# A change to a kernel

A Trainium2 kernel in raw Bass. Each change is traced through the code before it is run; then its result is given, and at the end why.

## The inputs

From the reference program:

~~~python
kernel_name = 'mk_cond_resid_d2_seqx_r8_5cfb20'
~~~

The reference program's inputs, by name, type and shape:

~~~text
x: float32 [32, 32, 256]
itok_B_0_7: int32 [32]
L0_cond_weights: float32 [8, 32, 32]
L1_cond_Wg: float32 [256, 1024]
L1_cond_Wu: float32 [256, 1024]
L1_cond_Wd: float32 [1024, 256]
L1_cond_Ag: float32 [8, 256, 16]
L1_cond_Bg: float32 [8, 16, 1024]
L1_cond_Au: float32 [8, 256, 16]
L1_cond_Bu: float32 [8, 16, 1024]
L1_cond_Ad: float32 [8, 1024, 16]
L1_cond_Bd: float32 [8, 16, 256]
~~~

## The kernel

This version passes the check below.

~~~python
from contextlib import ExitStack
import concourse.bass as bass
from concourse import mybir
F32 = mybir.dt.float32
F32R = mybir.dt.float32r
I32 = mybir.dt.int32
ALU = mybir.AluOpType
ACT = mybir.ActivationFunctionType
AX = mybir.AxisListType
ENG = mybir.EngineType
def cond_resid_kernel(nc, x, idx, w0, Wg, Wu, Wd, A_in, B_all, A_down, out):
    S, C, D = x.shape
    N, R2, BW = B_all.shape
    R = R2 // 2
    I = Wg.shape[1]
    P = 128
    SG = P // C
    G = S // SG
    K = D // P
    CH = 512
    NC = I // CH
    T = CH // P
    KK = NC * T
    Q = G * NC
    LR = SG * R
    WX = 2 * LR + D
    assert 2 * LR == P and SG * C == P and 2 * R == C and BW == 2 * I + D
    with ExitStack() as ctx:
        def sb(name, shape, dt=F32):
            return ctx.enter_context(nc.sbuf_tensor(name, shape, dt))
        def sem(name):
            return ctx.enter_context(nc.semaphore(name))
        def bank(name):
            return ctx.enter_context(nc.psum_tensor(name, [P, 512], F32))
        idx_i = sb("idx_i", [P, S], I32)
        idx_f = sb("idx_f", [P, G, SG])
        own = sb("own", [P, 2 * SG])
        idx_own = sb("idx_own", [P, G])
        n_row = sb("n_row", [P, N])
        act_warm = sb("act_warm", [P, 1])
        onehot = sb("onehot", [P, G, N])
        idx_sel = sb("idx_sel", [P, G, SG])
        ident = sb("ident", [P, P])
        w0_rep = sb("w0_rep", [P, C, N])
        w0_own = sb("w0_own", [P, G, C])
        w0_diag = sb("w0_diag", [P, G, SG, C])
        x_sb = sb("x_sb", [P, G, D])
        x1 = sb("x1", [P, G, K, P])
        xT = sb("xT", [P, G, 4, P])
        xs_hi = sb("xs_hi", [P, 2, 4, P], F32R)
        xs_lo = sb("xs_lo", [P, 2, 4, P], F32R)
        a_raw = sb("a_raw", [P, 2, N, K, R])
        a_grp = sb("a_grp", [P, 2, K, 2, SG, R])
        xa = sb("xa", [P, 2, 2, SG, 2, R])
        w_raw = sb("w_raw", [P, NC, 2, K, CH])
        w_hi = sb("w_hi", [P, 2, K, I], F32R)
        w_lo = sb("w_lo", [P, 2, K, I], F32R)
        row = sb("row", [P, 1], I32)
        row_bit = sb("row_bit", [P, 1], I32)
        is_lo = sb("is_lo", [P, 1])
        sign_lo = sb("sign_lo", [P, 1])
        b_raw = sb("b_raw", [P, 2, 2 * I])
        bd_raw = sb("bd_raw", [P, 2, D])
        b_grp = sb("b_grp", [P, 2, 2 * I], F32R)
        bd_grp = sb("bd_grp", [P, 2, D], F32R)
        ad_raw = sb("ad_raw", [P, N, KK, R])
        ad_hl = sb("ad_hl", [P, N, 2, KK, R], F32R)
        wd_raw = sb("wd_raw", [P, NC, T, D])
        wdx = sb("wdx", [P, 2, KK, WX], F32R)
        sg = sb("sg", [P, 2, CH])
        h = sb("h", [P, 2, T, P])
        hT_hi = sb("hT_hi", [P, 2, T, P], F32R)
        hT_lo = sb("hT_lo", [P, 2, T, P], F32R)
        xd = sb("xd", [P, SG, 2, R])
        xd_hi = sb("xd_hi", [P, P], F32R)
        xd_lo = sb("xd_lo", [P, P], F32R)
        out_sb = sb("out_sb", [P, 2, D])
        w0_prod = sg
        gate_ps = [bank(f"gate_ps{i}") for i in range(2)]
        up_ps = [bank(f"up_ps{i}") for i in range(2)]
        y_ps = [bank(f"y_ps{i}") for i in range(2)]
        hT_ps = bank("hT_ps")
        xdT_ps = bank("xdT_ps")
        l0_ps, x1T_ps, a_ps, xaT_ps = gate_ps, up_ps, y_ps, [hT_ps, xdT_ps]
        idx_in = sem("idx_in")
        w0_in = sem("w0_in")
        x_in = [sem(f"x_in{i}") for i in range(G // 2)]
        a_in = sem("a_in")
        wg_in = [sem(f"wg_in{c}") for c in range(NC)]
        wu_in = [sem(f"wu_in{c}") for c in range(NC)]
        ad_in = sem("ad_in")
        wd_in = sem("wd_in")
        b_raw_in = [sem(f"b_raw_in{i}") for i in range(2)]
        bd_raw_in = [sem(f"bd_raw_in{i}") for i in range(2)]
        b_gate_hi_ready = sem("b_gate_hi_ready")
        b_gate_ready = sem("b_gate_ready")
        b_up_hi_ready = sem("b_up_hi_ready")
        b_up_ready = sem("b_up_ready")
        bd_hi_ready = sem("bd_hi_ready")
        bd_grp_ready = sem("bd_grp_ready")
        row_ready = sem("row_ready")
        consts_ready = sem("consts_ready")
        out_sent = [sem(f"out_sent{i}") for i in range(2)]
        dve_step = sem("dve_step")
        ident_step = sem("ident_step")
        ident_ready = sem("ident_ready")
        n_row_ready = sem("n_row_ready")
        diag_zeroed = sem("diag_zeroed")
        w0_own_ready = sem("w0_own_ready")
        diag_ready = sem("diag_ready")
        l0_done = sem("l0_done")
        x1_ready = sem("x1_ready")
        x1T_done = sem("x1T_done")
        x1T_ready = sem("x1T_ready")
        a_grp_ready = sem("a_grp_ready")
        a_done = sem("a_done")
        xa_ready = sem("xa_ready")
        xaT_done = sem("xaT_done")
        xaT_ready = sem("xaT_ready")
        split_hi = sem("split_hi")
        split_lo = sem("split_lo")
        xs_hi_ready = sem("xs_hi_ready")
        xs_lo_ready = sem("xs_lo_ready")
        ad_grp_ready = sem("ad_grp_ready")
        gate_done = sem("gate_done")
        up_done = sem("up_done")
        silu_ready = sem("silu_ready")
        h_ready = sem("h_ready")
        hT_done = sem("hT_done")
        hT_hi_ready = sem("hT_hi_ready")
        hT_lo_ready = sem("hT_lo_ready")
        down_done = sem("down_done")
        xd_ready = sem("xd_ready")
        xdT_done = sem("xdT_done")
        xd_hi_ready = sem("xd_hi_ready")
        xd_lo_ready = sem("xd_lo_ready")
        y_done = sem("y_done")
        out_ready = sem("out_ready")
        def w_chunk(mat, c, arrived):
            cols = slice(c * CH, (c + 1) * CH)
            return (w_raw[:, c, mat], w_hi[:, mat, :, cols], w_lo[:, mat, :, cols], (arrived, 16))
        WD = slice(LR, LR + D)
        splits = [
            w_chunk(0, 0, wg_in[0]),
            w_chunk(1, 0, wu_in[0]),
            w_chunk(0, 1, wg_in[1]),
            w_chunk(1, 1, wu_in[1]),
            (ad_raw[:], ad_hl[:, :, 0], ad_hl[:, :, 1], (ad_in, 16)),
            (wd_raw[:, 0], wdx[:, 0, 0:T, WD], wdx[:, 1, 0:T, WD], (wd_in, 16)),
            (wd_raw[:, 1], wdx[:, 0, T:KK, WD], wdx[:, 1, T:KK, WD], (wd_in, 16)),
        ]
        W_SPLIT, AD_SPLIT, WD_SPLIT = {(0, 0): 1, (1, 0): 2, (0, 1): 3, (1, 1): 4}, 5, (6, 7)
        SPLIT_AT = {5: [0], 6: [1], 9: [2], 10: [3, 4]}
        STEPS = G + 3
        B_AT, XS_AT = 7, 8
        def by_tile(ap):
            return ap.rearrange("q (p k) -> q k p", k=K)
        def rank_cols(g):
            return slice(0, LR) if g % 2 == 0 else slice(D, D + LR)
        def out_cols(g):
            return slice(LR, LR + D) if g % 2 == 0 else slice(0, D)
        tok = x.rearrange("(g s) c d -> (s c) g d", g=G)
        out_tok = out.rearrange("(g s) c d -> g (s c) d", g=G)
        block = ctx.enter_context(nc.Block())
        def load_x(eng, i):
            eng.dma_start(x_sb[:, 2 * i:2 * i + 2], tok[:, 2 * i:2 * i + 2]).then_inc(x_in[i], 16)
        def load_w(eng, c):
            for m, (W, arrived) in enumerate(((Wg, wg_in), (Wu, wu_in))):
                eng.dma_start(w_raw[:, c, m], W.rearrange("(p k) i -> p k i", k=K)[:, :, c * CH:(c + 1) * CH]
                              ).then_inc(arrived[c], 16)
        @block.sync
        def _(sp):
            sp.dma_start(idx_i[:], idx.partition_broadcast(P)).then_inc(idx_in, 16)
            sp.dma_start(w0_rep[:], w0).then_inc(w0_in, 16)
            for i in range(2, G // 2):
                load_x(sp, i)
            load_w(sp, 0)
            sp.wait_ge(idx_in, 16)
            def gather_b(g):
                _, ns = nc.values_load_multi_w_load_instructions(
                    idx_i[0:1, SG * g:SG * (g + 1)], engines=[ENG.SP], min_val=0, max_val=N - 1,
                    skip_runtime_bounds_check_because="adapter indices are 0..N-1")
                if g >= 2:
                    sp.wait_ge(b_up_ready, g - 1)
                for s in range(SG):
                    rows = B_all[bass.ds(ns[s], 1), :, 0:2 * I].rearrange("a r i -> (a r) i")
                    sp.dma_start(b_raw[s * C:(s + 1) * C, g % 2], rows).then_inc(b_raw_in[g % 2], 16)
                if g == 0:
                    load_w(sp, 1)
                    sp.dma_start(ad_raw[:], A_down).then_inc(ad_in, 16)
                    sp.dma_start(wd_raw[:].rearrange("p c t d -> p c (t d)"),
                                 Wd.rearrange("(c p t) d -> p c (t d)", c=NC, t=T)).then_inc(wd_in, 16)
                if g >= 2:
                    sp.wait_ge(bd_grp_ready, g - 1)
                for s in range(SG):
                    rows = B_all[bass.ds(ns[s], 1), :, 2 * I:BW].rearrange("a r i -> (a r) i")
                    sp.dma_start(bd_raw[s * C:(s + 1) * C, g % 2], rows).then_inc(bd_raw_in[g % 2], 16)
            def store(g):
                sp.wait_ge(out_ready, g + 1)
                sp.dma_start(out_tok[g], out_sb[:, g % 2]).then_inc(out_sent[g % 2], 16)
            gather_b(0)
            gather_b(1)
            for g in range(G):
                if g + 2 < G:
                    gather_b(g + 2)
                if g >= 2:
                    store(g - 2)
            store(G - 2)
            store(G - 1)
            for b in range(2):
                sp.wait_ge(out_sent[b], 16 * (G // 2))
        @block.gpsimd
        def _(pool):
            pool.memset(ident[:], 0.0).then_inc(ident_step, 1)
            pool.wait_ge(ident_step, 1)
            pool.affine_select(out=ident[:], in_=ident[:], compare_op=ALU.not_equal, fill=1.0, base=0,
                               pattern=[[-1, P]], channel_multiplier=1).then_inc(ident_ready, 1)
            pool.memset(w0_diag[:], 0.0).then_inc(diag_zeroed, 1)
            pool.iota(row[:], pattern=[[0, 1]], base=0, channel_multiplier=1).then_inc(row_ready, 1)
            pool.wait_ge(idx_in, 16)
            pool.wait_ge(a_in, 16)
            def adapters(g):
                _, ns = nc.values_load_multi_w_load_instructions(
                    idx_i[0:1, SG * g:SG * (g + 1)], engines=[ENG.Pool], min_val=0, max_val=N - 1,
                    skip_runtime_bounds_check_because="adapter indices are 0..N-1")
                return ns
            for g in range(G):
                ns = adapters(g)
                if g >= 2:
                    pool.wait_ge(a_done, g - 1)
                for s in range(SG):
                    last = pool.tensor_copy(
                        a_grp[:, g % 2, :, :, s, :],
                        a_raw[:, :, bass.ds(ns[s], 1), :, :].rearrange("p m a k r -> p k (m a) r"))
                last.then_inc(a_grp_ready, 1)
            pool.wait_ge(split_hi, AD_SPLIT)
            pool.wait_ge(split_lo, AD_SPLIT)
            for g in range(G):
                ns = adapters(g)
                at = 0 if g % 2 == 0 else LR + D
                if g >= 2:
                    pool.wait_ge(down_done, NC * (g - 1))
                for s in range(SG):
                    last = pool.tensor_copy(
                        wdx[:, :, :, at + s * R:at + (s + 1) * R].rearrange("p l t r -> p (l t) r"),
                        ad_hl[:, bass.ds(ns[s], 1)].rearrange("p a l t r -> p (a l t) r"))
                last.then_inc(ad_grp_ready, 1)
        @block.scalar
        def _(act):
            load_x(act, 0)
            act.dma_start(a_raw[:], A_in).then_inc(a_in, 16)
            load_x(act, 1)
            act.wait_ge(n_row_ready, 1)
            act.activation(act_warm[:], n_row[:, 0:1], ACT.Silu)
            act.wait_ge(diag_zeroed, 1)
            for i in range(G // 2):
                act.wait_ge(w0_own_ready, i + 1)
                gs = slice(2 * i, 2 * i + 2)
                for s in range(SG):
                    rows = slice(s * C, (s + 1) * C)
                    last = act.activation(w0_diag[rows, gs, s, :], w0_own[rows, gs, :], ACT.Copy)
                last.then_inc(diag_ready, 1)
            def x1T_out(g):
                act.wait_ge(x1T_done, g + 1)
                act.activation(xT[:, g, 0:K], x1T_ps[g % 2][:, 0:K * P].rearrange("p (k t) -> p k t", k=K),
                               ACT.Copy).then_inc(x1T_ready, 1)
            def xaT_out(g):
                act.wait_ge(xaT_done, g + 1)
                act.activation(xT[:, g, K:K + 2], xaT_ps[g % 2][:, 0:2 * P].rearrange("p (m t) -> p m t", m=2),
                               ACT.Copy).then_inc(xaT_ready, 1)
            def weight_hi(i):
                raw, hi, _, (arrived, count) = splits[i]
                act.wait_ge(arrived, count)
                act.activation(hi, raw, ACT.Copy).then_inc(split_hi, 1)
            def group_hi(g):
                act.wait_ge(x1T_ready, g + 1)
                act.wait_ge(xaT_ready, g + 1)
                if g >= 2:
                    act.wait_ge(up_done, NC * (g - 1))
                act.activation(xs_hi[:, g % 2], xT[:, g], ACT.Copy).then_inc(xs_hi_ready, 1)
            def b_hi(g, mat):
                act.wait_ge(b_raw_in[g % 2], 16 * SG * (g // 2 + 1))
                if g == 0:
                    act.wait_ge(consts_ready, 2)
                if g >= 2:
                    act.wait_ge((gate_done, up_done)[mat], NC * (g - 1))
                cols = slice(mat * I, (mat + 1) * I)
                act.activation(b_grp[:, g % 2, cols], b_raw[:, g % 2, cols], ACT.Copy, scale=sign_lo[:]
                               ).then_inc((b_gate_hi_ready, b_up_hi_ready)[mat], 1)
            def bd_hi(g):
                act.wait_ge(bd_raw_in[g % 2], 16 * SG * (g // 2 + 1))
                if g >= 2:
                    act.wait_ge(y_done, g - 1)
                act.activation(bd_grp[:, g % 2], bd_raw[:, g % 2], ACT.Copy, scale=sign_lo[:]).then_inc(bd_hi_ready, 1)
            for t in range(STEPS):
                if 1 <= t <= G:
                    x1T_out(t - 1)
                if 3 <= t:
                    xaT_out(t - 3)
                if t == B_AT:
                    b_hi(0, 0)
                    b_hi(0, 1)
                if t == XS_AT:
                    group_hi(0)
                for i in SPLIT_AT.get(t, []):
                    weight_hi(i)
            def silu(q):
                act.wait_ge(gate_done, q + 1)
                if q >= 2:
                    act.wait_ge(h_ready, q - 1)
                act.activation(sg[:, q % 2], gate_ps[q % 2][:], ACT.Silu).then_inc(silu_ready, 1)
            def hidden_hi(q):
                act.wait_ge(hT_done, q + 1)
                if q >= 2:
                    act.wait_ge(down_done, q - 1)
                act.activation(hT_hi[:, q % 2], hT_ps[:].rearrange("p (t n) -> p t n", t=T),
                               ACT.Copy).then_inc(hT_hi_ready, 1)
            def rank_hi(g):
                act.wait_ge(xdT_done, g + 1)
                if g >= 1:
                    act.wait_ge(y_done, g)
                act.activation(xd_hi[:], xdT_ps[:, 0:P], ACT.Copy).then_inc(xd_hi_ready, 1)
            for q in range(Q + 1):
                g, c = q // NC, q % NC
                if q < Q:
                    silu(q)
                if q >= 1:
                    hidden_hi(q - 1)
                if c == 0 and g + 1 < G:
                    group_hi(g + 1)
                if c == 1 and g >= 1:
                    rank_hi(g - 1)
                if q == 0:
                    weight_hi(5)
                if q == 1:
                    weight_hi(6)
                    bd_hi(0)
                if q < Q and g + 1 < G:
                    b_hi(g + 1, c)
                if c == 1 and g + 1 < G:
                    bd_hi(g + 1)
            rank_hi(G - 1)
        @block.tensor
        def _(pe):
            def l0(g):
                if g % 2 == 0:
                    pe.wait_ge(diag_ready, g // 2 + 1)
                    pe.wait_ge(x_in[g // 2], 16)
                if g >= 2:
                    pe.wait_ge(x1_ready, g - 1)
                pe.matmul(l0_ps[g % 2][:, 0:D], w0_diag[:, g].rearrange("p s c -> p (s c)"), x_sb[:, g],
                          start=True, stop=True).then_inc(l0_done, 1)
            def x1_turn(g):
                if g == 0:
                    pe.wait_ge(ident_ready, 1)
                pe.wait_ge(x1_ready, g + 1)
                if g >= 2:
                    pe.wait_ge(x1T_ready, g - 1)
                for k in range(K):
                    mm = pe.transpose(x1T_ps[g % 2][:, k * P:(k + 1) * P], x1[:, g, k], ident[:])
                mm.then_inc(x1T_done, 1)
            def rank_in(g):
                pe.wait_ge(x1T_ready, g + 1)
                pe.wait_ge(a_grp_ready, g + 1)
                if g >= 2:
                    pe.wait_ge(xa_ready, g - 1)
                for k in range(K):
                    mm = pe.matmul(a_ps[g % 2][:, 0:2 * LR], xT[:, g, k],
                                   a_grp[:, g % 2, k].rearrange("p m s r -> p (m s r)"),
                                   start=(k == 0), stop=(k == K - 1))
                mm.then_inc(a_done, 1)
            def xa_turn(g):
                pe.wait_ge(xa_ready, g + 1)
                if g >= 2:
                    pe.wait_ge(xaT_ready, g - 1)
                for m in range(2):
                    mm = pe.transpose(xaT_ps[g % 2][:, m * P:(m + 1) * P],
                                      xa[:, g % 2, m].rearrange("p s l r -> p (s l r)"), ident[:])
                mm.then_inc(xaT_done, 1)
            for t in range(STEPS):
                if t < G:
                    l0(t)
                if 1 <= t <= G:
                    x1_turn(t - 1)
                if 2 <= t <= G + 1:
                    rank_in(t - 2)
                if 3 <= t:
                    xa_turn(t - 3)
            def half_mlp(q, mat, ps, done):
                g, c = q // NC, q % NC
                cols = slice(c * CH, (c + 1) * CH)
                b = g % 2
                if g == 0:
                    pe.wait_ge(split_hi, W_SPLIT[mat, c])
                    pe.wait_ge(split_lo, W_SPLIT[mat, c])
                for k in range(K):
                    pe.matmul(ps, xs_hi[:, b, k], w_hi[:, mat, k, cols], start=(k == 0), stop=False)
                    pe.matmul(ps, xs_hi[:, b, k], w_lo[:, mat, k, cols], start=False, stop=False)
                    pe.matmul(ps, xs_lo[:, b, k], w_hi[:, mat, k, cols], start=False, stop=False)
                if c == 0 and mat == 0:
                    pe.wait_ge(b_gate_ready, g + 1)
                if c == 0 and mat == 1:
                    pe.wait_ge(b_up_ready, g + 1)
                rows = b_grp[:, b, mat * I + c * CH:mat * I + (c + 1) * CH]
                pe.matmul(ps, xs_hi[:, b, K + mat], rows, start=False, stop=False)
                pe.matmul(ps, xs_lo[:, b, K + mat], rows, start=False, stop=True).then_inc(done, 1)
            def gate(q):
                g, c = q // NC, q % NC
                if c == 0:
                    pe.wait_ge(xs_hi_ready, g + 1)
                    pe.wait_ge(xs_lo_ready, g + 1)
                if q >= 2:
                    pe.wait_ge(silu_ready, q - 1)
                half_mlp(q, 0, gate_ps[q % 2][:], gate_done)
            def up(q):
                if q >= 2:
                    pe.wait_ge(h_ready, q - 1)
                half_mlp(q, 1, up_ps[q % 2][:], up_done)
            def hidden_turn(q):
                pe.wait_ge(h_ready, q + 1)
                if q == 0:
                    pe.wait_ge(xaT_ready, G)
                else:
                    pe.wait_ge(hT_hi_ready, q)
                    pe.wait_ge(hT_lo_ready, q)
                for t in range(T):
                    mm = pe.transpose(hT_ps[:, t * P:(t + 1) * P], h[:, q % 2, t], ident[:])
                mm.then_inc(hT_done, 1)
            def down(q):
                g, c = q // NC, q % NC
                if c == 0:
                    pe.wait_ge(ad_grp_ready, g + 1)
                    if g >= 2:
                        pe.wait_ge(out_ready, g - 1)
                if g == 0:
                    pe.wait_ge(split_hi, WD_SPLIT[c])
                    pe.wait_ge(split_lo, WD_SPLIT[c])
                pe.wait_ge(hT_hi_ready, q + 1)
                pe.wait_ge(hT_lo_ready, q + 1)
                at = 0 if g % 2 == 0 else LR
                ps = y_ps[g % 2][:, 0:LR + D]
                for t in range(T):
                    kk = c * T + t
                    hi, lo = (wdx[:, l, kk, at:at + LR + D] for l in range(2))
                    pe.matmul(ps, hT_hi[:, q % 2, t], hi, start=(kk == 0), stop=False)
                    pe.matmul(ps, hT_hi[:, q % 2, t], lo, start=False, stop=False)
                    mm = pe.matmul(ps, hT_lo[:, q % 2, t], hi, start=False, stop=(kk == KK - 1))
                mm.then_inc(down_done, 1)
            def rank_turn(g):
                pe.wait_ge(xd_ready, g + 1)
                if g >= 1:
                    pe.wait_ge(xd_hi_ready, g)
                    pe.wait_ge(xd_lo_ready, g)
                pe.transpose(xdT_ps[:, 0:P], xd[:].rearrange("p s l r -> p (s l r)"), ident[:]).then_inc(xdT_done, 1)
            def rank_out(g):
                pe.wait_ge(bd_grp_ready, g + 1)
                pe.wait_ge(xd_hi_ready, g + 1)
                pe.wait_ge(xd_lo_ready, g + 1)
                ps = y_ps[g % 2][:, out_cols(g)]
                pe.matmul(ps, xd_hi[:], bd_grp[:, g % 2], start=False, stop=False, skip_group_check=True)
                pe.matmul(ps, xd_lo[:], bd_grp[:, g % 2], start=False, stop=True,
                          skip_group_check=True).then_inc(y_done, 1)
            for q in range(Q + 1):
                g, c = q // NC, q % NC
                if q < Q:
                    gate(q)
                if q >= 1:
                    hidden_turn(q - 1)
                if c == 1 and g >= 1:
                    rank_turn(g - 1)
                if q < Q:
                    up(q)
                if c == 1 and g >= 1:
                    rank_out(g - 1)
                if q >= 1:
                    down(q - 1)
            rank_turn(G - 1)
            rank_out(G - 1)
        @block.vector
        def _(dve):
            steps = 0
            def chain(ins):
                nonlocal steps
                steps += 1
                ins.then_inc(dve_step, 1)
                dve.wait_ge(dve_step, steps)
            for n in range(N):
                last = dve.memset(n_row[:, n:n + 1], float(n))
            last.then_inc(n_row_ready, 1)
            chain(dve.memset(own[:], 0.0))
            for s in range(SG):
                last = dve.memset(own[s * C:(s + 1) * C, s:2 * SG:SG], 1.0)
            chain(last)
            dve.wait_ge(idx_in, 16)
            chain(dve.tensor_copy(idx_f[:].rearrange("p g s -> p (g s)"), idx_i[:]))
            own_g = own[:, 0:SG].unsqueeze(1).to_broadcast([P, G, SG])
            chain(dve.tensor_tensor(idx_sel[:], idx_f[:], own_g, ALU.mult))
            chain(dve.tensor_reduce(idx_own[:], idx_sel[:], AX.X, ALU.add))
            chain(dve.tensor_tensor(onehot[:], idx_own[:].unsqueeze(2).to_broadcast([P, G, N]),
                                    n_row[:].unsqueeze(1).to_broadcast([P, G, N]), ALU.is_equal))
            dve.wait_ge(row_ready, 1)
            chain(dve.tensor_scalar(row_bit[:], row[:], R, None, ALU.bitwise_and))
            dve.tensor_scalar(is_lo[:], row_bit[:], 1.0 / R, None, ALU.mult).then_inc(consts_ready, 1)
            dve.tensor_scalar(sign_lo[:], row_bit[:], -2.0 / R, 1.0, ALU.mult, ALU.add).then_inc(consts_ready, 1)
            dve.wait_ge(w0_in, 16)
            def own_weights(i):
                prod = w0_prod[:, i % 2].rearrange("p (g c n) -> p g c n", g=2, c=C)
                if i >= 2:
                    dve.wait_ge(w0_own_ready, i - 1)
                for j in range(2):
                    last = dve.tensor_tensor(
                        prod[:, j], w0_rep[:],
                        onehot[:, 2 * i + j].unsqueeze(1).to_broadcast([P, C, N]), ALU.mult)
                chain(last)
                dve.tensor_reduce(w0_own[:, 2 * i:2 * i + 2], prod, AX.X, ALU.add).then_inc(w0_own_ready, 1)
            def x1_add(g):
                dve.wait_ge(l0_done, g + 1)
                dve.tensor_tensor(x1[:, g], by_tile(l0_ps[g % 2][:, 0:D]), by_tile(x_sb[:, g]),
                                  ALU.add).then_inc(x1_ready, 1)
            def xa_place(g):
                dve.wait_ge(a_done, g + 1)
                if g >= 2:
                    dve.wait_ge(xaT_done, g - 1)
                dve.tensor_tensor(
                    xa[:, g % 2].rearrange("p m s l r -> p (m s) l r"),
                    a_ps[g % 2][:, 0:2 * LR].rearrange("p (j r) -> p j r", r=R).unsqueeze(2)
                    .to_broadcast([P, 2 * SG, 2, R]),
                    own[:].unsqueeze(2).unsqueeze(3).to_broadcast([P, 2 * SG, 2, R]), ALU.mult).then_inc(xa_ready, 1)
            def weight_lo(i):
                raw, hi, lo, _ = splits[i]
                dve.wait_ge(split_hi, i + 1)
                dve.tensor_tensor(lo, raw, hi.bitcast(F32), ALU.subtract).then_inc(split_lo, 1)
            def b_lo(g, mat):
                dve.wait_ge((b_gate_hi_ready, b_up_hi_ready)[mat], g + 1)
                rows = b_grp[:, g % 2, mat * I:(mat + 1) * I]
                dve.scalar_tensor_tensor(out=rows, in0=b_raw[:, g % 2, mat * I:(mat + 1) * I], scalar=is_lo[:],
                                         in1=rows.bitcast(F32), op0=ALU.mult, op1=ALU.add
                                         ).then_inc((b_gate_ready, b_up_ready)[mat], 1)
            def bd_lo(g):
                dve.wait_ge(bd_hi_ready, g + 1)
                dve.scalar_tensor_tensor(out=bd_grp[:, g % 2], in0=bd_raw[:, g % 2], scalar=is_lo[:],
                                         in1=bd_grp[:, g % 2].bitcast(F32), op0=ALU.mult, op1=ALU.add
                                         ).then_inc(bd_grp_ready, 1)
            def group_lo(g):
                dve.wait_ge(xs_hi_ready, g + 1)
                dve.tensor_tensor(xs_lo[:, g % 2], xT[:, g], xs_hi[:, g % 2].bitcast(F32),
                                  ALU.subtract).then_inc(xs_lo_ready, 1)
            own_weights(0)
            own_weights(1)
            for t in range(STEPS):
                if t < G:
                    x1_add(t)
                if t in (0, 2):
                    own_weights(2 + t // 2)
                if 2 <= t <= G + 1:
                    xa_place(t - 2)
                if t == B_AT:
                    b_lo(0, 0)
                    b_lo(0, 1)
                if t == XS_AT:
                    group_lo(0)
                for i in SPLIT_AT.get(t, []):
                    weight_lo(i)
            def hidden_lo(q):
                dve.wait_ge(hT_hi_ready, q + 1)
                dve.tensor_tensor(hT_lo[:, q % 2], hT_ps[:].rearrange("p (t n) -> p t n", t=T),
                                  hT_hi[:, q % 2].bitcast(F32), ALU.subtract).then_inc(hT_lo_ready, 1)
            def hidden(q):
                dve.wait_ge(silu_ready, q + 1)
                dve.wait_ge(up_done, q + 1)
                if q >= 2:
                    dve.wait_ge(hT_done, q - 1)
                dve.tensor_tensor(h[:, q % 2], up_ps[q % 2][:].rearrange("n (p t) -> n t p", t=T),
                                  sg[:, q % 2].rearrange("n (p t) -> n t p", t=T), ALU.mult).then_inc(h_ready, 1)
            def rank_place(g):
                dve.wait_ge(down_done, NC * (g + 1))
                if g >= 1:
                    dve.wait_ge(xdT_done, g)
                dve.tensor_tensor(
                    xd[:], y_ps[g % 2][:, rank_cols(g)].rearrange("p (s r) -> p s r", s=SG).unsqueeze(2)
                    .to_broadcast([P, SG, 2, R]),
                    own[:, 0:SG].unsqueeze(2).unsqueeze(3).to_broadcast([P, SG, 2, R]), ALU.mult).then_inc(xd_ready, 1)
            def rank_lo(g):
                dve.wait_ge(xd_hi_ready, g + 1)
                dve.tensor_tensor(xd_lo[:], xdT_ps[:, 0:P], xd_hi[:].bitcast(F32), ALU.subtract).then_inc(xd_lo_ready, 1)
            def final(g):
                dve.wait_ge(y_done, g + 1)
                if g >= 2:
                    dve.wait_ge(out_sent[g % 2], 16 * (g // 2))
                dve.tensor_tensor(by_tile(out_sb[:, g % 2]), by_tile(y_ps[g % 2][:, out_cols(g)]), x1[:, g],
                                  ALU.add).then_inc(out_ready, 1)
            for q in range(Q + 1):
                g, c = q // NC, q % NC
                if c == 1 and g >= 1:
                    rank_place(g - 1)
                if q >= 1:
                    hidden_lo(q - 1)
                if c == 1 and g >= 1:
                    rank_lo(g - 1)
                if q < Q:
                    hidden(q)
                if c == 1 and g >= 1:
                    final(g - 1)
                if c == 0 and g + 1 < G:
                    group_lo(g + 1)
                if q == 0:
                    weight_lo(5)
                if q == 1:
                    weight_lo(6)
                    bd_lo(0)
                if q < Q and g + 1 < G:
                    b_lo(g + 1, c)
                if c == 1 and g + 1 < G:
                    bd_lo(g + 1)
            rank_place(G - 1)
            rank_lo(G - 1)
            final(G - 1)
def kernel(x, itok_B_0_7, L0_cond_weights, L1_cond_Wg, L1_cond_Wu, L1_cond_Wd, L1_cond_Ag, L1_cond_Bg,
           L1_cond_Au, L1_cond_Bu, L1_cond_Ad, L1_cond_Bd):
    import numpy as _np
    import concourse.bacc as _bacc
    from concourse import mybir as _mybir
    from concourse.bass_utils import run_bass_kernel_spmd as _run
    P, T = 128, 4
    N, D, R = L1_cond_Ag.shape
    I = L1_cond_Ad.shape[1]
    a_in = _np.stack([L1_cond_Ag, L1_cond_Au]).reshape(2, N, P, D // P, R).transpose(2, 0, 1, 3, 4)
    a_down = _np.reshape(L1_cond_Ad, (N, I // (P * T), P, T, R)).transpose(2, 0, 1, 3, 4).reshape(P, N, I // P, R)
    w0 = _np.transpose(L0_cond_weights, (1, 2, 0))
    C = w0.shape[0]
    b_all = _np.concatenate([L1_cond_Bg, L1_cond_Bu, L1_cond_Bd], axis=2)
    data = {
        "x": x, "idx": itok_B_0_7, "w0": _np.concatenate([w0] * (P // C)),
        "Wg": L1_cond_Wg, "Wu": L1_cond_Wu, "Wd": L1_cond_Wd, "A_in": a_in,
        "B_all": _np.concatenate([b_all, b_all], axis=1), "A_down": a_down,
    }
    nc = _bacc.Bacc("TRN2", target_bir_lowering=False, num_devices=1)
    arrays, args = {}, []
    for name, a in data.items():
        a = _np.ascontiguousarray(a)
        arrays[f"in_{name}"] = a
        args.append(nc.dram_tensor(f"in_{name}", a.shape, _mybir.dt.from_np(a.dtype), kind="ExternalInput").ap())
    args.append(nc.dram_tensor("out_dram", x.shape, _mybir.dt.float32, kind="ExternalOutput").ap())
    cond_resid_kernel(nc, *args)
    r = _run(nc, [arrays], core_ids=[0])
    return r.results[0]["out_dram"]
~~~

## The check

Each version is built for the chip and then run in the instruction-level simulator with its race detector on. The run must end, and the outputs must be finite and agree with the reference within bounds. A version can fail by a data race, a semaphore race, a deadlock, NaN or inf, wrong values, a read of memory that it has not written, or a refusal by the build. The simulator fills memory that was never written with NaN and refuses most reads of bytes that still belong to an earlier tile. The race detector takes semaphore waits and drains, with what follows from them, as order. Queue order serves between TensorE's matmuls and transposes, except in the row-tile case below; on another engine it does not order a compute instruction's write after an earlier compute instruction's read, whatever the distance. It also counts as data races, when nothing orders them, two engines on one PSUM bank and 32-partition quadrant, reads included; two matmuls from different row tiles of one tiling mode into one bank and quadrant; and two Pool instructions in which different Q7 cores both read or both write the same 16 partitions, the cores being counted from each operand's start partition. A wait on an engine's compute instruction covers its earlier compute instructions. Most reads of SBUF or PSUM bytes last written under another tensor's name are refused, padding included.

## Change 1, to the kernel above

~~~diff
--- before.py
+++ after.py
@@ -42,6 +42,7 @@
         idx_sel = sb("idx_sel", [P, G, SG])
         ident = sb("ident", [P, P])
         w0_rep = sb("w0_rep", [P, C, N])
+        w0_prod = sb("w0_prod", [P, 2, C, N])
         w0_own = sb("w0_own", [P, G, C])
         w0_diag = sb("w0_diag", [P, G, SG, C])
         x_sb = sb("x_sb", [P, G, D])
@@ -75,13 +76,19 @@
         xd_hi = sb("xd_hi", [P, P], F32R)
         xd_lo = sb("xd_lo", [P, P], F32R)
         out_sb = sb("out_sb", [P, 2, D])
-        w0_prod = sg
         gate_ps = [bank(f"gate_ps{i}") for i in range(2)]
         up_ps = [bank(f"up_ps{i}") for i in range(2)]
         y_ps = [bank(f"y_ps{i}") for i in range(2)]
         hT_ps = bank("hT_ps")
-        xdT_ps = bank("xdT_ps")
-        l0_ps, x1T_ps, a_ps, xaT_ps = gate_ps, up_ps, y_ps, [hT_ps, xdT_ps]
+        side_ps = bank("side_ps")
+        def l0_at(g):
+            return (gate_ps[g] if g < 2 else side_ps)[:, 0:D]
+        def x1T_at(g):
+            return (up_ps[g] if g < 2 else side_ps)[:, D:D + K * P]
+        def a_at(g):
+            return (y_ps[g] if g < 2 else side_ps)[:, 0:2 * LR]
+        def xaT_at(g):
+            return (hT_ps, side_ps)[min(g, 1)][:, D:D + 2 * P]
         idx_in = sem("idx_in")
         w0_in = sem("w0_in")
         x_in = [sem(f"x_in{i}") for i in range(G // 2)]
@@ -89,7 +96,7 @@
         wg_in = [sem(f"wg_in{c}") for c in range(NC)]
         wu_in = [sem(f"wu_in{c}") for c in range(NC)]
         ad_in = sem("ad_in")
-        wd_in = sem("wd_in")
+        wd_in = [sem(f"wd_in{c}") for c in range(NC)]
         b_raw_in = [sem(f"b_raw_in{i}") for i in range(2)]
         bd_raw_in = [sem(f"bd_raw_in{i}") for i in range(2)]
         b_gate_hi_ready = sem("b_gate_hi_ready")
@@ -143,16 +150,13 @@
         splits = [
             w_chunk(0, 0, wg_in[0]),
             w_chunk(1, 0, wu_in[0]),
+            (ad_raw[:], ad_hl[:, :, 0], ad_hl[:, :, 1], (ad_in, 16)),
             w_chunk(0, 1, wg_in[1]),
             w_chunk(1, 1, wu_in[1]),
-            (ad_raw[:], ad_hl[:, :, 0], ad_hl[:, :, 1], (ad_in, 16)),
-            (wd_raw[:, 0], wdx[:, 0, 0:T, WD], wdx[:, 1, 0:T, WD], (wd_in, 16)),
-            (wd_raw[:, 1], wdx[:, 0, T:KK, WD], wdx[:, 1, T:KK, WD], (wd_in, 16)),
+            (wd_raw[:, 0], wdx[:, 0, 0:T, WD], wdx[:, 1, 0:T, WD], (wd_in[0], 16)),
+            (wd_raw[:, 1], wdx[:, 0, T:KK, WD], wdx[:, 1, T:KK, WD], (wd_in[1], 16)),
         ]
-        W_SPLIT, AD_SPLIT, WD_SPLIT = {(0, 0): 1, (1, 0): 2, (0, 1): 3, (1, 1): 4}, 5, (6, 7)
-        SPLIT_AT = {5: [0], 6: [1], 9: [2], 10: [3, 4]}
-        STEPS = G + 3
-        B_AT, XS_AT = 7, 8
+        W_SPLIT, AD_SPLIT, WD_SPLIT = {(0, 0): 1, (1, 0): 2, (0, 1): 4, (1, 1): 5}, 3, (6, 7)
         def by_tile(ap):
             return ap.rearrange("q (p k) -> q k p", k=K)
         def rank_cols(g):
@@ -172,8 +176,6 @@
         def _(sp):
             sp.dma_start(idx_i[:], idx.partition_broadcast(P)).then_inc(idx_in, 16)
             sp.dma_start(w0_rep[:], w0).then_inc(w0_in, 16)
-            for i in range(2, G // 2):
-                load_x(sp, i)
             load_w(sp, 0)
             sp.wait_ge(idx_in, 16)
             def gather_b(g):
@@ -186,10 +188,12 @@
                     rows = B_all[bass.ds(ns[s], 1), :, 0:2 * I].rearrange("a r i -> (a r) i")
                     sp.dma_start(b_raw[s * C:(s + 1) * C, g % 2], rows).then_inc(b_raw_in[g % 2], 16)
                 if g == 0:
+                    sp.dma_start(ad_raw[:], A_down).then_inc(ad_in, 16)
+                    load_x(sp, 1)
                     load_w(sp, 1)
-                    sp.dma_start(ad_raw[:], A_down).then_inc(ad_in, 16)
-                    sp.dma_start(wd_raw[:].rearrange("p c t d -> p c (t d)"),
-                                 Wd.rearrange("(c p t) d -> p c (t d)", c=NC, t=T)).then_inc(wd_in, 16)
+                    for c in range(NC):
+                        sp.dma_start(wd_raw[:, c].rearrange("p t d -> p (t d)"),
+                                     Wd.rearrange("(c p t) d -> c p (t d)", c=NC, t=T)[c]).then_inc(wd_in[c], 16)
                 if g >= 2:
                     sp.wait_ge(bd_grp_ready, g - 1)
                 for s in range(SG):
@@ -200,6 +204,8 @@
                 sp.dma_start(out_tok[g], out_sb[:, g % 2]).then_inc(out_sent[g % 2], 16)
             gather_b(0)
             gather_b(1)
+            for i in range(2, G // 2):
+                load_x(sp, i)
             for g in range(G):
                 if g + 2 < G:
                     gather_b(g + 2)
@@ -224,7 +230,7 @@
                     idx_i[0:1, SG * g:SG * (g + 1)], engines=[ENG.Pool], min_val=0, max_val=N - 1,
                     skip_runtime_bounds_check_because="adapter indices are 0..N-1")
                 return ns
-            for g in range(G):
+            def gather_a(g):
                 ns = adapters(g)
                 if g >= 2:
                     pool.wait_ge(a_done, g - 1)
@@ -233,11 +239,12 @@
                         a_grp[:, g % 2, :, :, s, :],
                         a_raw[:, :, bass.ds(ns[s], 1), :, :].rearrange("p m a k r -> p k (m a) r"))
                 last.then_inc(a_grp_ready, 1)
-            pool.wait_ge(split_hi, AD_SPLIT)
-            pool.wait_ge(split_lo, AD_SPLIT)
-            for g in range(G):
+            def gather_ad(g):
                 ns = adapters(g)
                 at = 0 if g % 2 == 0 else LR + D
+                if g == 0:
+                    pool.wait_ge(split_hi, AD_SPLIT)
+                    pool.wait_ge(split_lo, AD_SPLIT)
                 if g >= 2:
                     pool.wait_ge(down_done, NC * (g - 1))
                 for s in range(SG):
@@ -245,15 +252,22 @@
                         wdx[:, :, :, at + s * R:at + (s + 1) * R].rearrange("p l t r -> p (l t) r"),
                         ad_hl[:, bass.ds(ns[s], 1)].rearrange("p a l t r -> p (a l t) r"))
                 last.then_inc(ad_grp_ready, 1)
+            gather_a(0)
+            gather_a(1)
+            gather_a(2)
+            for g in range(G):
+                gather_ad(g)
+                if g + 3 < G:
+                    gather_a(g + 3)
         @block.scalar
         def _(act):
             load_x(act, 0)
             act.dma_start(a_raw[:], A_in).then_inc(a_in, 16)
-            load_x(act, 1)
             act.wait_ge(n_row_ready, 1)
             act.activation(act_warm[:], n_row[:, 0:1], ACT.Silu)
-            act.wait_ge(diag_zeroed, 1)
-            for i in range(G // 2):
+            def diagonal(i):
+                if i == 0:
+                    act.wait_ge(diag_zeroed, 1)
                 act.wait_ge(w0_own_ready, i + 1)
                 gs = slice(2 * i, 2 * i + 2)
                 for s in range(SG):
@@ -262,11 +276,11 @@
                 last.then_inc(diag_ready, 1)
             def x1T_out(g):
                 act.wait_ge(x1T_done, g + 1)
-                act.activation(xT[:, g, 0:K], x1T_ps[g % 2][:, 0:K * P].rearrange("p (k t) -> p k t", k=K),
+                act.activation(xT[:, g, 0:K], x1T_at(g).rearrange("p (k t) -> p k t", k=K),
                                ACT.Copy).then_inc(x1T_ready, 1)
             def xaT_out(g):
                 act.wait_ge(xaT_done, g + 1)
-                act.activation(xT[:, g, K:K + 2], xaT_ps[g % 2][:, 0:2 * P].rearrange("p (m t) -> p m t", m=2),
+                act.activation(xT[:, g, K:K + 2], xaT_at(g).rearrange("p (m t) -> p m t", m=2),
                                ACT.Copy).then_inc(xaT_ready, 1)
             def weight_hi(i):
                 raw, hi, _, (arrived, count) = splits[i]
@@ -292,18 +306,19 @@
                 if g >= 2:
                     act.wait_ge(y_done, g - 1)
                 act.activation(bd_grp[:, g % 2], bd_raw[:, g % 2], ACT.Copy, scale=sign_lo[:]).then_inc(bd_hi_ready, 1)
-            for t in range(STEPS):
-                if 1 <= t <= G:
-                    x1T_out(t - 1)
-                if 3 <= t:
-                    xaT_out(t - 3)
-                if t == B_AT:
-                    b_hi(0, 0)
-                    b_hi(0, 1)
-                if t == XS_AT:
-                    group_hi(0)
-                for i in SPLIT_AT.get(t, []):
-                    weight_hi(i)
+            diagonal(0)
+            weight_hi(0)
+            x1T_out(0)
+            x1T_out(1)
+            diagonal(1)
+            weight_hi(1)
+            xaT_out(0)
+            xaT_out(1)
+            group_hi(0)
+            for mat in range(2):
+                b_hi(0, mat)
+            for i in (2, 3, 4):
+                weight_hi(i)
             def silu(q):
                 act.wait_ge(gate_done, q + 1)
                 if q >= 2:
@@ -317,9 +332,11 @@
                                ACT.Copy).then_inc(hT_hi_ready, 1)
             def rank_hi(g):
                 act.wait_ge(xdT_done, g + 1)
+                if g + 3 < G:
+                    act.wait_ge(xaT_done, g + 4)
                 if g >= 1:
                     act.wait_ge(y_done, g)
-                act.activation(xd_hi[:], xdT_ps[:, 0:P], ACT.Copy).then_inc(xd_hi_ready, 1)
+                act.activation(xd_hi[:], side_ps[:, 0:P], ACT.Copy).then_inc(xd_hi_ready, 1)
             for q in range(Q + 1):
                 g, c = q // NC, q % NC
                 if q < Q:
@@ -330,15 +347,20 @@
                     group_hi(g + 1)
                 if c == 1 and g >= 1:
                     rank_hi(g - 1)
-                if q == 0:
-                    weight_hi(5)
+                if c == 1 and g + 2 < G:
+                    xaT_out(g + 2)
+                if q in (0, 1):
+                    weight_hi(5 + q)
                 if q == 1:
-                    weight_hi(6)
                     bd_hi(0)
                 if q < Q and g + 1 < G:
                     b_hi(g + 1, c)
                 if c == 1 and g + 1 < G:
                     bd_hi(g + 1)
+                if c == 0 and g + 2 < G:
+                    x1T_out(g + 2)
+                if c == 1 and g in (1, 3):
+                    diagonal((g + 3) // 2)
             rank_hi(G - 1)
         @block.tensor
         def _(pe):
@@ -347,45 +369,35 @@
                     pe.wait_ge(diag_ready, g // 2 + 1)
                     pe.wait_ge(x_in[g // 2], 16)
                 if g >= 2:
-                    pe.wait_ge(x1_ready, g - 1)
-                pe.matmul(l0_ps[g % 2][:, 0:D], w0_diag[:, g].rearrange("p s c -> p (s c)"), x_sb[:, g],
+                    pe.wait_ge(xaT_ready, g)
+                if g >= 4:
+                    pe.wait_ge(xd_lo_ready, g - 3)
+                pe.matmul(l0_at(g), w0_diag[:, g].rearrange("p s c -> p (s c)"), x_sb[:, g],
                           start=True, stop=True).then_inc(l0_done, 1)
             def x1_turn(g):
                 if g == 0:
                     pe.wait_ge(ident_ready, 1)
                 pe.wait_ge(x1_ready, g + 1)
-                if g >= 2:
-                    pe.wait_ge(x1T_ready, g - 1)
                 for k in range(K):
-                    mm = pe.transpose(x1T_ps[g % 2][:, k * P:(k + 1) * P], x1[:, g, k], ident[:])
+                    mm = pe.transpose(x1T_at(g)[:, k * P:(k + 1) * P], x1[:, g, k], ident[:])
                 mm.then_inc(x1T_done, 1)
             def rank_in(g):
                 pe.wait_ge(x1T_ready, g + 1)
                 pe.wait_ge(a_grp_ready, g + 1)
-                if g >= 2:
-                    pe.wait_ge(xa_ready, g - 1)
                 for k in range(K):
-                    mm = pe.matmul(a_ps[g % 2][:, 0:2 * LR], xT[:, g, k],
+                    mm = pe.matmul(a_at(g), xT[:, g, k],
                                    a_grp[:, g % 2, k].rearrange("p m s r -> p (m s r)"),
                                    start=(k == 0), stop=(k == K - 1))
                 mm.then_inc(a_done, 1)
             def xa_turn(g):
                 pe.wait_ge(xa_ready, g + 1)
-                if g >= 2:
-                    pe.wait_ge(xaT_ready, g - 1)
                 for m in range(2):
-                    mm = pe.transpose(xaT_ps[g % 2][:, m * P:(m + 1) * P],
+                    mm = pe.transpose(xaT_at(g)[:, m * P:(m + 1) * P],
                                       xa[:, g % 2, m].rearrange("p s l r -> p (s l r)"), ident[:])
                 mm.then_inc(xaT_done, 1)
-            for t in range(STEPS):
-                if t < G:
-                    l0(t)
-                if 1 <= t <= G:
-                    x1_turn(t - 1)
-                if 2 <= t <= G + 1:
-                    rank_in(t - 2)
-                if 3 <= t:
-                    xa_turn(t - 3)
+            for stage in (l0, x1_turn, rank_in, xa_turn):
+                for g in range(2):
+                    stage(g)
             def half_mlp(q, mat, ps, done):
                 g, c = q // NC, q % NC
                 cols = slice(c * CH, (c + 1) * CH)
@@ -419,7 +431,7 @@
             def hidden_turn(q):
                 pe.wait_ge(h_ready, q + 1)
                 if q == 0:
-                    pe.wait_ge(xaT_ready, G)
+                    pe.wait_ge(xaT_ready, 1)
                 else:
                     pe.wait_ge(hT_hi_ready, q)
                     pe.wait_ge(hT_lo_ready, q)
@@ -449,9 +461,10 @@
             def rank_turn(g):
                 pe.wait_ge(xd_ready, g + 1)
                 if g >= 1:
-                    pe.wait_ge(xd_hi_ready, g)
                     pe.wait_ge(xd_lo_ready, g)
-                pe.transpose(xdT_ps[:, 0:P], xd[:].rearrange("p s l r -> p (s l r)"), ident[:]).then_inc(xdT_done, 1)
+                if g + 3 < G:
+                    pe.wait_ge(xa_ready, g + 4)
+                pe.transpose(side_ps[:, 0:P], xd[:].rearrange("p s l r -> p (s l r)"), ident[:]).then_inc(xdT_done, 1)
             def rank_out(g):
                 pe.wait_ge(bd_grp_ready, g + 1)
                 pe.wait_ge(xd_hi_ready, g + 1)
@@ -462,18 +475,27 @@
                           skip_group_check=True).then_inc(y_done, 1)
             for q in range(Q + 1):
                 g, c = q // NC, q % NC
+                n = g + 2
                 if q < Q:
                     gate(q)
                 if q >= 1:
                     hidden_turn(q - 1)
+                if c == 0 and n < G:
+                    l0(n)
                 if c == 1 and g >= 1:
                     rank_turn(g - 1)
+                if c == 1 and n < G:
+                    xa_turn(n)
                 if q < Q:
                     up(q)
+                if c == 0 and n < G:
+                    x1_turn(n)
                 if c == 1 and g >= 1:
                     rank_out(g - 1)
                 if q >= 1:
                     down(q - 1)
+                if c == 0 and n < G:
+                    rank_in(n)
             rank_turn(G - 1)
             rank_out(G - 1)
         @block.vector
@@ -504,18 +526,17 @@
             dve.tensor_scalar(sign_lo[:], row_bit[:], -2.0 / R, 1.0, ALU.mult, ALU.add).then_inc(consts_ready, 1)
             dve.wait_ge(w0_in, 16)
             def own_weights(i):
-                prod = w0_prod[:, i % 2].rearrange("p (g c n) -> p g c n", g=2, c=C)
-                if i >= 2:
-                    dve.wait_ge(w0_own_ready, i - 1)
+                if i >= 1:
+                    dve.wait_ge(w0_own_ready, i)
                 for j in range(2):
                     last = dve.tensor_tensor(
-                        prod[:, j], w0_rep[:],
+                        w0_prod[:, j], w0_rep[:],
                         onehot[:, 2 * i + j].unsqueeze(1).to_broadcast([P, C, N]), ALU.mult)
                 chain(last)
-                dve.tensor_reduce(w0_own[:, 2 * i:2 * i + 2], prod, AX.X, ALU.add).then_inc(w0_own_ready, 1)
+                dve.tensor_reduce(w0_own[:, 2 * i:2 * i + 2], w0_prod[:], AX.X, ALU.add).then_inc(w0_own_ready, 1)
             def x1_add(g):
                 dve.wait_ge(l0_done, g + 1)
-                dve.tensor_tensor(x1[:, g], by_tile(l0_ps[g % 2][:, 0:D]), by_tile(x_sb[:, g]),
+                dve.tensor_tensor(x1[:, g], by_tile(l0_at(g)), by_tile(x_sb[:, g]),
                                   ALU.add).then_inc(x1_ready, 1)
             def xa_place(g):
                 dve.wait_ge(a_done, g + 1)
@@ -523,7 +544,7 @@
                     dve.wait_ge(xaT_done, g - 1)
                 dve.tensor_tensor(
                     xa[:, g % 2].rearrange("p m s l r -> p (m s) l r"),
-                    a_ps[g % 2][:, 0:2 * LR].rearrange("p (j r) -> p j r", r=R).unsqueeze(2)
+                    a_at(g).rearrange("p (j r) -> p j r", r=R).unsqueeze(2)
                     .to_broadcast([P, 2 * SG, 2, R]),
                     own[:].unsqueeze(2).unsqueeze(3).to_broadcast([P, 2 * SG, 2, R]), ALU.mult).then_inc(xa_ready, 1)
             def weight_lo(i):
@@ -546,21 +567,18 @@
                 dve.tensor_tensor(xs_lo[:, g % 2], xT[:, g], xs_hi[:, g % 2].bitcast(F32),
                                   ALU.subtract).then_inc(xs_lo_ready, 1)
             own_weights(0)
+            x1_add(0)
+            x1_add(1)
             own_weights(1)
-            for t in range(STEPS):
-                if t < G:
-                    x1_add(t)
-                if t in (0, 2):
-                    own_weights(2 + t // 2)
-                if 2 <= t <= G + 1:
-                    xa_place(t - 2)
-                if t == B_AT:
-                    b_lo(0, 0)
-                    b_lo(0, 1)
-                if t == XS_AT:
-                    group_lo(0)
-                for i in SPLIT_AT.get(t, []):
-                    weight_lo(i)
+            weight_lo(0)
+            xa_place(0)
+            xa_place(1)
+            weight_lo(1)
+            group_lo(0)
+            for mat in range(2):
+                b_lo(0, mat)
+            for i in (2, 3, 4):
+                weight_lo(i)
             def hidden_lo(q):
                 dve.wait_ge(hT_hi_ready, q + 1)
                 dve.tensor_tensor(hT_lo[:, q % 2], hT_ps[:].rearrange("p (t n) -> p t n", t=T),
@@ -582,7 +600,9 @@
                     own[:, 0:SG].unsqueeze(2).unsqueeze(3).to_broadcast([P, SG, 2, R]), ALU.mult).then_inc(xd_ready, 1)
             def rank_lo(g):
                 dve.wait_ge(xd_hi_ready, g + 1)
-                dve.tensor_tensor(xd_lo[:], xdT_ps[:, 0:P], xd_hi[:].bitcast(F32), ALU.subtract).then_inc(xd_lo_ready, 1)
+                if g + 3 < G:
+                    dve.wait_ge(xaT_ready, g + 4)
+                dve.tensor_tensor(xd_lo[:], side_ps[:, 0:P], xd_hi[:].bitcast(F32), ALU.subtract).then_inc(xd_lo_ready, 1)
             def final(g):
                 dve.wait_ge(y_done, g + 1)
                 if g >= 2:
@@ -591,27 +611,33 @@
                                   ALU.add).then_inc(out_ready, 1)
             for q in range(Q + 1):
                 g, c = q // NC, q % NC
+                n = g + 2
                 if c == 1 and g >= 1:
                     rank_place(g - 1)
+                if c == 0 and n < G:
+                    x1_add(n)
                 if q >= 1:
                     hidden_lo(q - 1)
                 if c == 1 and g >= 1:
                     rank_lo(g - 1)
                 if q < Q:
                     hidden(q)
+                if c == 1 and g in (1, 3):
+                    own_weights((g + 3) // 2)
                 if c == 1 and g >= 1:
                     final(g - 1)
                 if c == 0 and g + 1 < G:
                     group_lo(g + 1)
-                if q == 0:
-                    weight_lo(5)
+                if q in (0, 1):
+                    weight_lo(5 + q)
                 if q == 1:
-                    weight_lo(6)
                     bd_lo(0)
                 if q < Q and g + 1 < G:
                     b_lo(g + 1, c)
                 if c == 1 and g + 1 < G:
                     bd_lo(g + 1)
+                if c == 0 and n < G:
+                    xa_place(n)
             rank_place(G - 1)
             rank_lo(G - 1)
             final(G - 1)
~~~

### Trace

1. Hunks in order:
- New SBUF `w0_prod` replaces the alias on `sg`.
- `xdT_ps` becomes `side_ps`; `l0_at`, `x1T_at`, `a_at` and `xaT_at` choose banks.
- `wd_in` becomes a list; `splits` puts `ad` third; `SPLIT_AT`, `STEPS`, `B_AT` and `XS_AT` go.
- SP: x loads move, and the `wd` DMA is split per chunk.
- Pool: `gather_a` and `gather_ad` interleave.
- ACT: `diagonal` becomes a function, with a two-group prologue and later `x1T_out`, `xaT_out`, `diagonal`; `rank_hi` gains a wait on `xaT_done`.
- PE: a two-group prologue, with stages for n = g+2 inside the q loop; waits removed and added.
- DVE: matching moves; `rank_lo` gains a wait on `xaT_ready`.

2. Shapes. `xT` holds K+2 = 4 tiles, so K=2 and D=256. Old `own_weights` calls stop at i=3, so G=8 and Q=16. `SPLIT` keys give NC=2, I=1024. R=16 gives C=32, SG=4, LR=64. The old product view of 512 gives N=8.

3. Space. Large tensors: `wdx` 24576; `xT`, `w_raw`, `w_hi`, `w_lo`, `b_raw`, `b_grp` at 16384 each; `x_sb`, `x1`, `ad_hl`, `wd_raw` at 8192 each; the rest comes to about 50 KB. The old total is about 205600 bytes; `w0_prod` adds 2·32·8·4 = 2048, giving about 207600. The Trainium skill's SBUF page puts usable space near 208 KiB, 212992 bytes. It fits with about 5 KB to spare. PSUM: 2+2+2+1+1 = 8 banks.

4. Names. Are any removed names still used? `x1T_ps`, `l0_ps`, `a_ps`, `xaT_ps`, `xdT_ps`, `STEPS` have every use replaced. Column ranges in `side_ps`: l0 0:256, x1T 256:512, a 0:128, xaT 256:512, xd 0:128; all lie within 512 fp32.

5. Prologue banks.
- `gate(0)` overwrites `gate_ps[0]` after DVE's `x1_add(0)`: PE passed `pe.wait_ge(x1_ready, g + 1)` in `x1_turn`.
- `up_ps` readers on ACT are closed by `x1T_ready` in `rank_in`.
- `y_ps` readers on DVE are closed by `xa_ready` in `xa_turn`.
- `hT_ps` holds only xaT(0), closed by `pe.wait_ge(xaT_ready, 1)`.
- xaT(1) in `side_ps` is closed at `l0(2)` by `xaT_ready >= 2`.

6. `side_ps` across one trip, g=2 (n=4). At c=0, `l0(4)` waits `xaT_ready >= 4`, so `xaT_out(3)` has read, and `xd_lo_ready >= 1`, so `rank_lo(0)` has read; `rank_hi(0)` precedes that through `xd_hi_ready`. `x1_add(4)` reads; `x1_turn(4)` waits `x1_ready >= 5`. `x1T_out(4)` reads; `rank_in(4)` waits `x1T_ready >= 5`. `xa_place(4)` reads.
At c=1, `rank_turn(1)` waits `xa_ready >= 5` (g+4 with its own g=1), so that read is over before PE writes. `xa_turn(4)` then writes while the xd tile awaits its readers.

7. Can `rank_hi(1)` on ACT read the bank while `xa_turn(4)` writes it? The PSUM page makes any two engines on one bank and quadrant a collision, disjoint columns included. `act.wait_ge(xaT_done, g + 4)` is 5, which `xa_turn(4)` supplies. `rank_lo(1)` on DVE against `xaT_out(4)` on ACT: `dve.wait_ge(xaT_ready, g + 4)` is 5, issued by `xaT_out(4)`. Both pairs are ordered.

8. Last trips. `rank_turn(4)` at g=5 still takes the guard (7 < 8). `rank_turn(5)` at g=6 has none, but `xd_lo_ready >= 5` means `rank_lo(4)` finished, which waited `xaT_ready >= 8`. No further l0 stage exists. `rank_turn(6)` and `rank_turn(7)` are held by `xd_lo_ready` 6 and 7, which imply the dropped `xd_hi_ready` wait.

9. First trip, g=0: `l0(2)` needs `x_in[1]` (SP, inside `gather_b(0)`) and `diag_ready >= 2` (prologue `diagonal(1)`). `rank_in(2)` needs `a_grp_ready >= 3`: Pool runs `gather_a(2)` before `gather_ad(0)`. `rank_hi`, `rank_lo` and `rank_turn` do not run at g=0.

10. Deadlock round `l0(4)`? It needs `diag_ready >= 3`: `diagonal(2)` ends ACT's trip (1,1), after `b_hi(2,1)` and `bd_hi(2)`. `bd_hi(2)` needs `y_done >= 1` from `rank_out(0)` on PE in (1,1), and the `gather_b(2)` data, whose waits `b_up_ready >= 1` and `bd_grp_ready >= 1` are met by `b_lo(0,1)` and `bd_lo(0)`. `own_weights(2)` on DVE (1,1) follows `hidden(3)`, which needs `up(3)` in PE's (1,1). All precede PE's (2,0). `l0(6)` with `diagonal(3)` at (3,1) is alike.

11. Deadlock round `rank_in(n)`? Its `x1T_out(n)` is last in ACT's (g,0), behind `hidden_hi(2g-1)`, `group_hi(g+1)` and `b_hi(g+1,0)`. These need `hidden_turn(2g-1)` (earlier in PE's trip), `xaT_ready >= g+2` (ACT's previous trip) and `gate_done >= 2g`. On DVE, `x1_add(n)` comes before `hidden_lo(2g-1)`, while PE's `l0(n)` comes before `down(2g-1)`; `hidden_turn(2g-1)` needs only `hidden_lo(2g-2)` from the previous trip. No cycle.

12. Trip (g,1): PE's `rank_turn(g-1)` needs `rank_place(g-1)`, first on DVE, which needs `down(2g-1)` of (g,0), and `xa_place(g+2)`, last in DVE's (g,0). `xa_turn(g+2)` comes before `up`, so `rank_hi`, `xaT_out`, `rank_lo` can run before `hidden(2g+1)` waits on `up`. It advances.

13. Pool. `gather_ad(g)` waits `down_done >= 2(g-1)` before reusing its `wdx` columns, whose readers were the two downs of group g-2. `gather_a(5)` sits behind `gather_ad(2)`, which needs `down(1)` from PE's (1,0); `rank_in(5)` is in (3,0). `gather_a` reuse is held by `a_done`. The split order (ad third) matches `AD_SPLIT` 3 and `W_SPLIT` 4, 5; ACT and DVE both run 0 to 6 in order.

14. `w0_prod` reuse: `own_weights(1)` waits `w0_own_ready >= 1`, the prior reduce, before writing; `chain(last)` orders the product before its reduce, and covers j=0. `xa` slots are still held by `xaT_done >= n-1`. `group_hi(1)` at (0,0) has `xaT_ready >= 2` from the prologue.

15. DMAs: each `wd_in[c]` counts one DMA, 16. `x_in[i]` still has one increment source each. x loads 2 and 3 are issued before SP waits in `gather_b(2)`; `l0(4)` waits `x_in[2]`. `Wd` sliced `[c]` gives [P, T·D], matching `wd_raw[:, c]`.

16. Weighing: no fault found. The riskiest new access is `rank_hi` and `rank_lo` reading `side_ps` beside the next group's xaT; `act.wait_ge(xaT_done, g + 4)` and `dve.wait_ge(xaT_ready, g + 4)` close it, with `l0`'s waits closing the following write. The forecast is a pass.

Verdict before the run: it passes the check (chance of passing: 87 in 100).

### Result

The version passed the check.

## Why change 1 passed

A near version failed with a data race:

~~~text
PsumBankConflict: PSUM bank conflict (core 0): DVE READ(side_ps) and the earlier Activation READ(side_ps) both use PSUM bank 7, partitions 0-31, and nothing orders them: the earlier instruction is Activation instruction #44 and engine DVE is only synchronized with Activation instructions through #43.
Prior Instruction I-1197 : ACT Activation wait:S[xaT_done]>=4 out=[dt.float32@xT_set+1792:[[4096, 128], [1, 256]]] in=[dt.float32@side_ps_set+256:[[512, 128], [1, 256]], 0, 1, 0] func=ActivationFunctionType.Copy  update:S[xaT_ready]++1
[cut]
~~~

From that version to this one:

~~~diff
--- before.py
+++ after.py
@@ -601,4 +601,6 @@
             def rank_lo(g):
                 dve.wait_ge(xd_hi_ready, g + 1)
+                if g + 3 < G:
+                    dve.wait_ge(xaT_ready, g + 4)
                 dve.tensor_tensor(xd_lo[:], side_ps[:, 0:P], xd_hi[:].bitcast(F32), ALU.subtract).then_inc(xd_lo_ready, 1)
             def final(g):
~~~

The most fragile spot is `side_ps`, the one bank that carries l0, x1T, a and xaT for groups 2 and up, and also the xd tile. In a c == 1 trip, PE writes xd with `rank_turn(g - 1)` and then xaT with `xa_turn(n)`. ACT reads the bank twice (`rank_hi`, then `xaT_out`) and DVE reads it once (`rank_lo`).

The check counts two engines on one bank and quadrant as a race, reads included; the PSUM page also lists reads against reads as collisions. Separate columns (0:128 against 256:512) therefore do not help.

In the near version `rank_lo` waited only for `xd_hi_ready`, which `rank_hi` raises before `xaT_out` on the same queue. Its message shows this: the ACT read waits `S[xaT_done]>=4` and starts at `side_ps_set+256`, so it is `xaT_out(3)`, instruction #44, while DVE is synchronized only through #43. The DVE instruction is not printed; it is likely `rank_lo(0)`, and #43 likely `rank_hi(0)`.

The added `dve.wait_ge(xaT_ready, g + 4)` asks for 4 at g = 0, exactly the increment of that #44. On the other side, `act.wait_ge(xaT_done, g + 4)` keeps `rank_hi` off PE's write, and `pe.wait_ge(xd_lo_ready, g - 3)` holds the next `l0`.

The trace in hindsight. The forecast was right. Step 7 decided it: it tested `rank_lo(1)` on DVE against `xaT_out(4)` on ACT and closed the pair with the wait whose absence raced in the near version, there at `xaT_out(3)`.

Step 11 is false in "`hidden_turn(2g-1)` needs only `hidden_lo(2g-2)`": the code also has `pe.wait_ge(h_ready, q + 1)`, so `hidden(2g-1)`, and `hT_hi_ready` at 2g-1. These come from earlier trips, so the conclusion stands.

The space sum recounts to 205556 old and 207604 new bytes, about 5 KB under the page's 208 KiB. The pass settles the deadlock questions of steps 10 to 12 for the simulator; the chip was not run.

To carry over. When one PSUM bank is made to serve several stages, list every engine's reads of it and check that each pair on different engines is ordered, two reads at disjoint columns included. A wait on an earlier instruction of the other engine does not cover that engine's next read.
